# A change to a kernel

A Trainium2 kernel in Tile for eight cores. Each change is traced through the code before it is run; then its result is given, and at the end why.

## The inputs

From the reference program:

~~~python
kernel_name = 'mk_vit_tower_d1_tok_img512_r4_b5b8f3'
~~~

The reference program's inputs, by name, type and shape, before any split over the cores:

~~~text
x: bfloat16 [64, 112, 112, 3]
L0_tok_conv_w: bfloat16 [16, 16, 15, 128]
L0_tok_conv_b: bfloat16 [128]
L0_tok_gamma: bfloat16 [128]
L0_tok_beta: bfloat16 [128]
L0_tok_dense_w: bfloat16 [128, 128]
L0_tok_dense_b: bfloat16 [128]
L0_attn_gamma: bfloat16 [128]
L0_attn_w_qkv: bfloat16 [128, 1536]
L0_attn_w_out: bfloat16 [512, 128]
L0_ffn_Wg: bfloat16 [128, 8]
L0_ffn_W1: bfloat16 [8, 128, 512]
L0_ffn_b1: bfloat16 [8, 512]
L0_ffn_W2: bfloat16 [8, 512, 128]
L0_ffn_b2: bfloat16 [8, 128]
~~~

## The kernel

This version passes the check below. Lines that stand in the diff are not repeated here, as marked.

~~~python
import numpy as np
import ml_dtypes
import concourse.tile as tile
from concourse import mybir
ACT = mybir.ActivationFunctionType
ALU = mybir.AluOpType
AX = mybir.AxisListType
BF = mybir.dt.bfloat16
F32 = mybir.dt.float32
NIMG, GRID, D = 8, 7, 128
NT = GRID * GRID
TOK = NIMG * NT
NP = 4
PT = 2 * NT
W = 336
def input_shard_spec():
    return {"x": (("core_a", "core_b", "hbm"), None, None, None)}
def _bf(a):
    return np.asarray(a, dtype=np.float32).astype(ml_dtypes.bfloat16)
def _consts():
    def k(a, b):
        return a * 16 + b
    shift = np.zeros((128, 7, 128), np.float32)
    for a in range(8):
        for b in range(16):
            m = k(a, b)
            shift[m, 0, m] = 1
            if b + 1 < 16:
                shift[k(a, b + 1), 1, m] = 1
            if b - 1 >= 0:
                shift[k(a, b - 1), 2, m] = 1
            if a + 1 < 8:
                shift[k(a + 1, b), 3, m] = 1
            if a - 1 >= 0:
                shift[k(a - 1, b), 4, m] = 1
    for b in range(16):
        shift[k(0, b), 5, k(7, b)] = 1
        shift[k(7, b), 6, k(0, b)] = 1
    bord = np.zeros((128, 4, 32), np.float32)
    for b in range(16):
        bord[k(0, b), 0, b] = 1
        bord[k(7, b), 1, b] = 1
    for a in range(8):
# ... lines 44 to 61 stand in the diff
            for r in range(32):
                q = r if H == 0 else 24 + r
                ok = (q % 7 != 0) if g == 0 else (q % 7 != 6)
                mask[64 * H + 32 * g + r, 0] = 1.0 if ok else 0.0
    onehot = np.zeros((64, 8, 64), np.float32)
    for h in range(8):
        onehot[h, h, :] = 1.0
    oh = np.zeros((128, 512), np.float32)
    oh[0:64] = onehot.reshape(64, 512)
    oh[64:128] = onehot.reshape(64, 512)
# ... lines 72 to 77 stand in the diff
    wide_d = nc.inline_tensor(wide_np, name="c_wide")
    cs_d = nc.inline_tensor(cs_np, name="c_cs")
    mask_d = nc.inline_tensor(mask_np, name="c_mask")
    out = outs[0]
    with (
        tc.sbuf_pool(name="const", bufs=1) as cp,
# ... lines 84 to 170 stand in the diff
                mm = [(bm[0], chan(0, 3)) if g == 0 else (bm[1], chan(1, 4)),
                      (bm[2], chan(g, 1)), (bm[3], chan(g, 2))]
                for i, (l, r) in enumerate(mm):
# ... lines 174 to 380 stand in the diff
            dd = wp.tile([PT, 1], F32, name="dd")
            nc.vector.tensor_tensor(dd[:], m8[:, 1:2], m8[:, 0:1], op=ALU.subtract)
            th = wp.tile([PT, 1], F32, name="th")
            nc.scalar.activation(th[:], dd[:], ACT.Tanh, scale=0.5)
# ... lines 385 to 419 stand in the diff
~~~

## The check

Each version is built for the chip and then run in the instruction-level simulator with its race detector on. The run must end, and the outputs must be finite and agree with the reference within bounds. A version can fail by a data race, a semaphore race, a deadlock, NaN or inf, wrong values, a read of memory that it has not written, or a refusal by the build. The simulator fills memory that was never written with NaN and refuses most reads of bytes that still belong to an earlier tile. Tile gives a tile its slot at its first write; tiles of one tag take their slots in the order in which the code first writes them, while other ready work may be reordered; a deadlock over slots is found when the kernel is built.

## Change 1, to the kernel above

~~~diff
--- before.py
+++ after.py
@@ -44,18 +44,18 @@
         bord[k(a, 0), 2, 16 + a] = 1
         bord[k(a, 15), 3, 24 + a] = 1
     cen = np.eye(128) - 1.0 / 128
-    wide = np.concatenate([shift.reshape(128, -1), bord.reshape(128, -1), cen], axis=1)
+    drop = np.eye(128)
+    drop[127, :] = -1.0
+    drop[127, 127] = 0.0
+    wide = np.concatenate([shift.reshape(128, -1), bord.reshape(128, -1), cen, drop], axis=1)
     pos = np.arange(NT, dtype=np.float64)
     inv = 1.0 / 10000.0 ** (np.arange(0, 64, 2, dtype=np.float64) / 64)
     fr = np.repeat(pos[:, None] * inv[None, :], 2, axis=-1)
     cos, sin = np.cos(fr).T, np.sin(fr).T
-    cs = np.zeros((128, 2, 2, PT), np.float32)
+    cs = np.zeros((128, 2, 4, NT), np.float32)
     for h in range(2):
-        for i in range(2):
-            cs[64 * h:64 * h + 64, 0, 0, NT * i:NT * i + NT] = cos * 0.125
-            cs[64 * h:64 * h + 64, 0, 1, NT * i:NT * i + NT] = sin * 0.125
-            cs[64 * h:64 * h + 64, 1, 0, NT * i:NT * i + NT] = cos
-            cs[64 * h:64 * h + 64, 1, 1, NT * i:NT * i + NT] = sin
+        cs[64 * h:64 * h + 64, 0] = cos[:, None, :]
+        cs[64 * h:64 * h + 64, 1] = sin[:, None, :]
     mask = np.zeros((128, 1), np.float32)
     for H in range(2):
         for g in range(2):
@@ -72,6 +72,7 @@
     return _bf(wide), _bf(np.concatenate([cs.reshape(128, -1), oh], axis=1)), mask
 def kernel(tc: tile.TileContext, ins: dict, outs: list) -> None:
     nc = tc.nc
+    HT = 2 * PT
     pre = "L0_"
     x, conv_w = ins["x"], ins[pre + "tok_conv_w"]
     wide_np, cs_np, mask_np = _consts()
@@ -84,87 +85,146 @@
         tc.sbuf_pool(name="work", bufs=2) as wp,
         tc.psum_pool(name="ps", bufs=1) as pp,
     ):
-        wide = cp.tile([128, 7 * 128 + 128 + 128], BF, name="wide")
+        def mmt(shape, name, dt=F32):
+            return pp.tile(shape, dt, name=name, tag="mm", bufs=3)
+        def big(shape, name, dt=F32):
+            return pp.tile(shape, dt, name=name, tag="u", bufs=2)
+        warm = cp.tile([128, 512], BF, name="warm")
+        nc.vector.memset(warm[:], 0.0)
+        X = cp.tile([128, 10, W], BF, name="X")
+        nc.vector.memset(X[0:32, 0, :], 0.0)
+        nc.vector.memset(X[96:128, 0, :], 0.0)
+        xq = x[:, :, :, :].rearrange("i h w c -> (i h) (w c)").rearrange("(q r) c -> q r c", r=16)
+        wide = cp.tile([128, 10 * 128], BF, name="wide")
         nc.sync.dma_start(out=wide[:], in_=wide_d[:, :])
+        for H in range(2):
+            q0 = 24 * H
+            nc.scalar.dma_start(out=X[64 * H:64 * H + 32, 1:9, :], in_=xq[q0:q0 + 32, 0:8, :])
+            nc.sync.dma_start(out=X[64 * H + 32:64 * H + 64, 1:9, :], in_=xq[q0:q0 + 32, 8:16, :])
+        nc.gpsimd.dma_start(out=X[1:32, 0, :], in_=xq[0:31, 15, :])
+        nc.gpsimd.dma_start(out=X[64:96, 0, :], in_=xq[23:55, 15, :])
+        nc.gpsimd.dma_start(out=X[32:64, 0, :], in_=xq[1:33, 0, :])
+        nc.gpsimd.dma_start(out=X[96:127, 0, :], in_=xq[25:56, 0, :])
+        mask = cp.tile([128, 1], F32, name="mask")
+        nc.gpsimd.dma_start(out=mask[:], in_=mask_d[:, :])
         wn = cp.tile([128, 2, 1920], BF, name="wn")
         cw = conv_w[:, :, :, :].rearrange("(h a) b c d -> (a b) h (c d)", h=2)
-        X = cp.tile([128, 10, W], BF, name="X")
-        xr = x[:, :, :, :].rearrange("i h w c -> (i h) (w c)")
-        def xrows(q0, nq, r0, nr):
-            a = xr[16 * q0 + r0:16 * q0 + r0 + nr, :]
-            return bass_rows(xr, q0, nq, r0, nr)
-        def bass_rows(ap, q0, nq, r0, nr):
-            base = 16 * q0 + r0
-            full = ap.rearrange("(q r) c -> q r c", r=16)
-            s = r0
-            if 0 <= s and s + nr <= 16:
-                return full[q0:q0 + nq, s:s + nr, :]
-            raise ValueError
-        nc.sync.dma_start(out=wn[:, 0, :], in_=cw[:, 0, :])
-        nc.scalar.dma_start(out=wn[:, 1, :], in_=cw[:, 1, :])
-        nc.vector.memset(X[0:32, 0, :], 0.0)
-        nc.vector.memset(X[96:128, 0, :], 0.0)
-        for H in range(2):
-            q0 = 24 * H
-            nc.sync.dma_start(out=X[64 * H:64 * H + 32, 1:9, :], in_=bass_rows(xr, q0, 32, 0, 8))
-            nc.scalar.dma_start(out=X[64 * H + 32:64 * H + 64, 1:9, :], in_=bass_rows(xr, q0, 32, 8, 8))
-        nc.gpsimd.dma_start(out=X[1:32, 0, :], in_=bass_rows(xr, 0, 31, 15, 1)[:, 0, :])
-        nc.gpsimd.dma_start(out=X[64:96, 0, :], in_=bass_rows(xr, 23, 32, 15, 1)[:, 0, :])
-        nc.gpsimd.dma_start(out=X[32:64, 0, :], in_=bass_rows(xr, 1, 32, 0, 1)[:, 0, :])
-        nc.gpsimd.dma_start(out=X[96:127, 0, :], in_=bass_rows(xr, 25, 31, 0, 1)[:, 0, :])
-        mask = cp.tile([128, 1], F32, name="mask")
-        nc.gpsimd.dma_start(out=mask[:], in_=mask_d[:, :])
-        csoh = cp.tile([128, 2 * 2 * PT + 512], BF, name="csoh")
-        nc.sync.dma_start(out=csoh[:], in_=cs_d[:, :])
-        CS = csoh[:, 0:4 * PT].rearrange("p (k r t) -> p k r t", k=2, r=2)
-        OH = csoh[:, 4 * PT:].rearrange("p (h m) -> p h m", h=8)
-        def col(name, src, dt=BF, n=128):
+        for s in range(5):
+            eng = nc.scalar if s % 2 == 0 else nc.sync
+            eng.dma_start(out=wn[:, :, 384 * s:384 * s + 384], in_=cw[:, :, 384 * s:384 * s + 384])
+        def col(name, src, dt=BF):
             t = cp.tile([128, 1], dt, name=name)
             nc.gpsimd.dma_start(out=t[:], in_=src)
             return t
         cb_c = col("cb_c", ins[pre + "tok_conv_b"][:].unsqueeze(1))
         ga_c = col("ga_c", ins[pre + "tok_gamma"][:].unsqueeze(1))
         be_c = col("be_c", ins[pre + "tok_beta"][:].unsqueeze(1))
-        gq_c = col("gq_c", ins[pre + "attn_gamma"][:].unsqueeze(1))
         dw = cp.tile([128, 128], BF, name="dw")
         nc.sync.dma_start(out=dw[:], in_=ins[pre + "tok_dense_w"][:, :])
+        wq = cp.tile([128, 1536], BF, name="wq")
+        nc.scalar.dma_start(out=wq[:], in_=ins[pre + "attn_w_qkv"][:, :])
+        csoh = cp.tile([128, 2 * HT + 512], BF, name="csoh")
+        nc.sync.dma_start(out=csoh[:], in_=cs_d[:, :])
+        OH = csoh[:, 2 * HT:].rearrange("p (h m) -> p h m", h=8)
         db = cp.tile([1, 128], BF, name="db")
         nc.gpsimd.dma_start(out=db[:], in_=ins[pre + "tok_dense_b"][:].unsqueeze(0))
-        wq = cp.tile([128, 1536], BF, name="wq")
-        nc.sync.dma_start(out=wq[:], in_=ins[pre + "attn_w_qkv"][:, :])
+        gq_c = col("gq_c", ins[pre + "attn_gamma"][:].unsqueeze(1))
+        w1n = cp.tile([128, 8, 512], BF, name="w1n")
+        w1 = cp.tile([128, 8, 512], BF, name="w1")
+        w1s = ins[pre + "ffn_W1"][:, :, :].rearrange("e d f -> d e f")
+        nc.sync.dma_start(out=w1n[:, 0:4], in_=w1s[:, 0:4])
         wo = cp.tile([128, 4, 128], BF, name="wo")
-        nc.scalar.dma_start(out=wo[:], in_=ins[pre + "attn_w_out"][:, :].rearrange("(m p) d -> p m d", p=128))
+        nc.sync.dma_start(out=wo[:], in_=ins[pre + "attn_w_out"][:, :].rearrange("(m p) d -> p m d", p=128))
+        nc.sync.dma_start(out=w1n[:, 4:8], in_=w1s[:, 4:8])
         wg = cp.tile([128, 8], BF, name="wg")
         nc.gpsimd.dma_start(out=wg[:], in_=ins[pre + "ffn_Wg"][:, :])
         b2 = cp.tile([8, 128], BF, name="b2")
         nc.gpsimd.dma_start(out=b2[:], in_=ins[pre + "ffn_b2"][:, :])
-        w1n = cp.tile([128, 8, 512], BF, name="w1n")
-        nc.sync.dma_start(out=w1n[:], in_=ins[pre + "ffn_W1"][:, :, :].rearrange("e d f -> d e f"))
-        w1l = cp.tile([128, 8, 512], BF, name="w1l")
-        nc.sync.dma_start(out=w1l[0:127], in_=ins[pre + "ffn_W1"][:, 127, :].partition_broadcast(127))
-        w2 = cp.tile([128, 32, 128], BF, name="w2")
-        nc.sync.dma_start(
-            out=w2[:], in_=ins[pre + "ffn_W2"][:, :, :].rearrange("e (k p) d -> p (e k) d", p=128))
+        nc.gpsimd.dma_start(
+            out=w1[127:128].rearrange("p e f -> p (e f)"),
+            in_=ins[pre + "ffn_b1"][:, :].rearrange("e f -> (e f)").unsqueeze(0))
+        w2 = cp.tile([128, 8, 2, 256], BF, name="w2")
+        w2s = ins[pre + "ffn_W2"][:, :, :].rearrange("e (h p k) d -> p e h (k d)", h=2, k=2)
+        nc.sync.dma_start(out=w2[:, 0:4], in_=w2s[:, 0:4])
+        nc.sync.dma_start(out=w2[:, 4:8], in_=w2s[:, 4:8])
         ident = wide[:, 0:128]
         sh = [wide[:, 128 * i:128 * i + 128] for i in range(7)]
         bm = [wide[:, 896 + 32 * i:896 + 32 * i + 32] for i in range(4)]
         cen = wide[:, 1024:1152]
+        drop = wide[:, 1152:1280]
+        XB = cp.tile([128, 7, 3, 32], BF, name="XB")
+        nc.gpsimd.memset(XB[:], 0.0)
+        ones = cp.tile([128, 128], BF, name="ones")
+        nc.gpsimd.memset(ones[:], 1.0)
+        twos = cp.tile([8, 128], BF, name="twos")
+        nc.gpsimd.memset(twos[:], 2.0)
+        mhalf = cp.tile([128, 2], F32, name="mhalf")
+        nc.gpsimd.memset(mhalf[:], -0.5)
+        xnT, qk, mT, wi, va, EX = [], [], [], [], [], []
+        for H in range(2):
+            t = cp.tile([128, 212], BF, name=f"xnT{H}")
+            nc.gpsimd.memset(t[:, HT:], 0.0)
+            xnT.append(t)
+            t = cp.tile([128, 8, 212], BF, name=f"qk{H}")
+            nc.gpsimd.memset(t[:, :, HT:], 0.0)
+            qk.append(t)
+        for p in range(NP):
+            t = cp.tile([128, 128], BF, name=f"mT{p}")
+            nc.gpsimd.memset(t[:], 0.0)
+            mT.append(t)
+            t = cp.tile([PT, 2, 128], BF, name=f"wi{p}")
+            nc.gpsimd.memset(t[:, :, 127:128], 1.0)
+            wi.append(t)
+            t = cp.tile([128, 8, 65], BF, name=f"v{p}")
+            nc.gpsimd.memset(t[:, :, 64:65], 1.0)
+            va.append(t)
+            t = cp.tile([128, 2, 212], BF, name=f"ex{p}")
+            nc.gpsimd.memset(t[:, :, HT:], 1.0)
+            EX.append(t)
+        ps = big([128, 512], "ps_warm")
+        for i in range(9):
+            nc.tensor.matmul(ps[:], lhsT=warm[:, 0:128], rhs=warm[:], start=True, stop=True)
+        XJ = cp.tile([128, 7, 8, 48], BF, name="XJ")
+        xm = X[:, 1:9, :].rearrange("p a (j e) -> p j a e", j=7)
+        nc.vector.tensor_copy(XJ[:, 0:4], xm[:, 0:4])
+        nc.vector.tensor_copy(XJ[:, 4:7], xm[:, 4:7])
+        nc.vector.tensor_scalar(
+            XB[:, :, :, 0:16], X[:, 0, :].rearrange("p (j b c) -> p j c b", j=7, b=16),
+            mask[:, 0:1], None, op0=ALU.mult)
+        xj = XJ[:].rearrange("p j a (b c) -> p a j b c", c=3)
+        for c in range(3):
+            nc.gpsimd.tensor_copy(XB[:, 1:7, c, 16:24], xj[:, :, 0:6, 15, c].rearrange("p a j -> p j a"))
+            nc.gpsimd.tensor_copy(XB[:, 0:6, c, 24:32], xj[:, :, 1:7, 0, c].rearrange("p a j -> p j a"))
+        XT = cp.tile([128, 4, 7, 128], BF, name="XT")
+        for kt in range(4):
+            rows = 128 if kt < 3 else 96
+            tp = big([128, 7, 128], "ps_xt", BF)
+            for j in range(7):
+                src = (XJ[:, j].rearrange("p a (b c) -> p (a b) c", c=3)[:, :, kt] if kt < 3
+                       else XB[:, j].rearrange("p c b -> p (c b)"))
+                nc.tensor.transpose(tp[0:rows, j, :], src, ident)
+            if kt % 2 == 0:
+                nc.vector.tensor_copy(XT[0:rows, kt], tp[0:rows])
+            else:
+                nc.scalar.copy(XT[0:rows, kt], tp[0:rows])
         def chan(h, s):
             return wn[:, h, 384 * s:384 * s + 384]
         we = cp.tile([128, 2, 3, 128], BF, name="we")
-        for h in range(2):
-            ps = pp.tile([128, 384], F32, name="ps_we", tag="mm", bufs=3)
-            mm = [(sh[0], chan(h, 0)), (sh[1], chan(h, 1)), (sh[2], chan(h, 2)),
-                  (sh[3], chan(h, 3)), (sh[4], chan(h, 4)),
-                  (sh[5], chan(1, 3)) if h == 0 else (sh[6], chan(0, 4))]
-            for i, (l, r) in enumerate(mm):
-                nc.tensor.matmul(ps[:], lhsT=l, rhs=r, start=(i == 0), stop=(i == 5))
-            if h == 0:
-                nc.scalar.copy(we[:, h].rearrange("p c d -> p (c d)"), ps[:])
-            else:
-                nc.vector.tensor_copy(we[:, h].rearrange("p c d -> p (c d)"), ps[:])
+        psw = [mmt([128, 384], f"ps_we{h}") for h in range(2)]
+        for s in range(5):
+            for h in range(2):
+                mm = [(sh[s], chan(h, s))]
+                if h == 0 and s == 3:
+                    mm.append((sh[5], chan(1, 3)))
+                if h == 1 and s == 4:
+                    mm.append((sh[6], chan(0, 4)))
+                for i, (l, r) in enumerate(mm):
+                    nc.tensor.matmul(psw[h][:], lhsT=l, rhs=r, start=(s == 0 and i == 0),
+                                     stop=(s == 4 and i == len(mm) - 1))
+        nc.scalar.copy(we[:, 0].rearrange("p c d -> p (c d)"), psw[0][:])
+        nc.vector.tensor_copy(we[:, 1].rearrange("p c d -> p (c d)"), psw[1][:])
         wb = cp.tile([96, 2, 128], BF, name="wb")
-        ps = pp.tile([128, 2, 128], F32, name="ps_wb", tag="mm", bufs=3)
+        ps = mmt([128, 2, 128], "ps_wb")
         for g in range(2):
             for c in range(3):
                 o = ps[32 * c:32 * c + 32, g, :]
@@ -174,207 +234,183 @@
                     nc.tensor.matmul(o, lhsT=l, rhs=r[:, 128 * c:128 * c + 128],
                                      start=(i == 0), stop=(i == 2), tile_position=(0, 32 * c))
         nc.vector.tensor_copy(wb[:], ps[0:96])
-        XB = cp.tile([128, 7, 3, 32], BF, name="XB")
-        nc.gpsimd.memset(XB[:], 0.0)
-        nc.vector.tensor_scalar(
-            XB[:, :, :, 0:16], X[:, 0, :].rearrange("p (j b c) -> p j c b", j=7, b=16),
-            mask[:, 0:1], None, op0=ALU.mult)
-        XJ = cp.tile([128, 7, 8, 48], BF, name="XJ")
-        xm = X[:, 1:9, :].rearrange("p a (j e) -> p j a e", j=7)
-        nc.vector.tensor_copy(XJ[:, 0:4], xm[:, 0:4])
-        nc.scalar.copy(XJ[:, 4:7], xm[:, 4:7])
-        xj = XJ[:].rearrange("p j a (b c) -> p a j b c", c=3)
-        for c in range(3):
-            nc.gpsimd.tensor_copy(XB[:, 1:7, c, 16:24], xj[:, :, 0:6, 15, c].rearrange("p a j -> p j a"))
-            nc.gpsimd.tensor_copy(XB[:, 0:6, c, 24:32], xj[:, :, 1:7, 0, c].rearrange("p a j -> p j a"))
-        XT = cp.tile([128, 8, TOK], BF, name="XT")
-        for kt in range(4):
-            rows = 128 if kt < 3 else 96
-            tp = pp.tile([128, 7, 128], BF, name="ps_xt", tag="tp", bufs=2)
-            for j in range(7):
-                src = XJ[:, j].rearrange("p a (b c) -> p (a b) c", c=3)[:, :, kt] if kt < 3 else XB[:, j].rearrange("p c b -> p (c b)")
-                nc.tensor.transpose(tp[0:rows, j, :], src, ident)
-            for H in range(2):
-                v = tp[0:rows, :, 64 * H:64 * H + 64].rearrange("p j (g q) -> p g j q", g=2)
-                v = v[:, :, :, 4 * H:4 * H + 28]
-                for g in range(2):
-                    ki = g * 3 + kt if kt < 3 else 6 + g
-                    o = XT[0:rows, ki, 196 * H:196 * H + 196].rearrange("p (q j) -> p j q", j=7)
-                    if (kt + g) % 2 == 0:
-                        nc.vector.tensor_copy(o, v[:, g])
-                    else:
-                        nc.scalar.copy(o, v[:, g])
+        yT = cp.tile([128, TOK], BF, name="yT")
+        ysq = cp.tile([128, TOK], BF, name="ysq")
+        for H in range(2):
+            ps = mmt([128, 196], "ps_y")
+            for n, kt in enumerate((0, 1, 2, 4, 5, 6, 3, 7)):
+                g, c = kt // 4, kt % 4
+                a = 68 * H + 32 * g
+                if c < 3:
+                    l, r = we[:, g, c, :], XT[:, c, :, a:a + 28]
+                else:
+                    l, r = wb[:, g, :], XT[0:96, 3, :, a:a + 28]
+                nc.tensor.matmul(ps[:], lhsT=l, rhs=r.rearrange("p j q -> p q j"), start=(n == 0), stop=(n == 7))
+            sl = slice(196 * H, 196 * H + 196)
+            nc.vector.tensor_scalar(yT[:, sl], ps[:], cb_c[:, 0:1], None, op0=ALU.add)
+            nc.scalar.activation(ysq[:, sl], ps[:], ACT.Square, bias=cb_c[:, 0:1])
         gd = cp.tile([128, 128], BF, name="gd")
         nc.gpsimd.tensor_scalar(gd[:], dw[:], ga_c[:, 0:1], None, op0=ALU.mult)
         gc = cp.tile([128, 129], BF, name="gc")
-        ps = pp.tile([128, 128], F32, name="ps_gc", tag="mm", bufs=3)
+        ps = mmt([128, 128], "ps_gc")
         nc.tensor.matmul(ps[:], lhsT=cen, rhs=gd[:], start=True, stop=True)
         nc.vector.tensor_copy(gc[:, 0:128], ps[:])
         nc.vector.memset(gc[:, 128:129], 1.0 / 128)
-        ones = cp.tile([128, 128], BF, name="ones")
-        nc.gpsimd.memset(ones[:], 1.0)
         beb = cp.tile([128, 128], BF, name="beb")
         nc.gpsimd.tensor_scalar(beb[:], ones[:], be_c[:, 0:1], None, op0=ALU.mult)
-        ps = pp.tile([128, 128], F32, name="ps_bias", tag="mm", bufs=3)
+        ps = mmt([128, 128], "ps_bias")
         nc.tensor.matmul(ps[:], lhsT=beb[:], rhs=dw[:], start=True, stop=False)
         nc.tensor.matmul(ps[:], lhsT=ones[0:1, :], rhs=db[:], start=False, stop=True)
         biasB = cp.tile([128, 128], F32, name="biasB")
         nc.vector.tensor_copy(biasB[:], ps[:])
-        twos = cp.tile([8, 128], BF, name="twos")
-        nc.gpsimd.memset(twos[:], 2.0)
-        ps = pp.tile([128, 128], F32, name="ps_b2", tag="mm", bufs=3)
+        wr = cp.tile([128, 512, 2], BF, name="wr")
+        wv2 = wq[:, 0:1024].rearrange("p (i two) -> p i two", two=2)
+        nc.vector.tensor_scalar(wr[:, :, 0], wv2[:, :, 1], -1.0, None, op0=ALU.mult)
+        nc.vector.tensor_copy(wr[:, :, 1], wv2[:, :, 0])
+        wrf = wr[:].rearrange("p i two -> p (i two)")
+        ps = mmt([128, 128], "ps_b2")
         nc.tensor.matmul(ps[:], lhsT=twos[:], rhs=b2[:], start=True, stop=True)
         b2B = cp.tile([128, 128], F32, name="b2B")
         nc.vector.tensor_copy(b2B[:], ps[:])
-        wp_q = cp.tile([128, 1536], BF, name="wp_q")
-        nc.vector.tensor_scalar(wp_q[:], wq[:], gq_c[:, 0:1], None, op0=ALU.mult)
-        wr = cp.tile([128, 512, 2], BF, name="wr")
-        wv2 = wp_q[:, 0:1024].rearrange("p (i two) -> p i two", two=2)
-        nc.gpsimd.tensor_scalar(wr[:, :, 0], wv2[:, :, 1], -1.0, None, op0=ALU.mult)
-        nc.gpsimd.tensor_copy(wr[:, :, 1], wv2[:, :, 0])
-        wrf = wr[:].rearrange("p i two -> p (i two)")
-        w1 = cp.tile([128, 8, 512], BF, name="w1")
-        for e in range(8):
-            nc.gpsimd.tensor_tensor(w1[0:127, e], w1n[0:127, e], w1l[0:127, e], op=ALU.subtract)
-        nc.gpsimd.dma_start(
-            out=w1[127:128].rearrange("p e f -> p (e f)"),
-            in_=ins[pre + "ffn_b1"][:, :].rearrange("e f -> (e f)").unsqueeze(0))
-        w1f = w1[:].rearrange("p e f -> p (e f)")
-        mhalf = cp.tile([128, 1], F32, name="mhalf")
-        nc.gpsimd.memset(mhalf[:], -0.5)
         res = cp.tile([PT, NP, 128], BF, name="res")
-        yT = cp.tile([128, TOK], BF, name="yT")
-        ysq = cp.tile([128, TOK], BF, name="ysq")
-        for H in range(2):
-            ps = pp.tile([128, 196], F32, name="ps_y", tag="mm", bufs=3)
-            for kt in range(8):
-                if kt < 6:
-                    l = we[:, kt // 3, kt % 3, :]
-                    r = XT[:, kt, 196 * H:196 * H + 196]
-                else:
-                    l, r = wb[:, kt - 6, :], XT[0:96, kt, 196 * H:196 * H + 196]
-                nc.tensor.matmul(ps[:], lhsT=l, rhs=r, start=(kt == 0), stop=(kt == 7))
-            sl = slice(196 * H, 196 * H + 196)
-            nc.vector.tensor_scalar(yT[:, sl], ps[:], cb_c[:, 0:1], None, op0=ALU.add)
-            nc.gpsimd.tensor_tensor(ysq[:, sl], yT[:, sl], yT[:, sl], op=ALU.mult)
-        def ln_scale(v_ap, eps, floor, tag):
-            t = wp.tile([PT, 1], F32, name="lnv_" + tag)
-            s = wp.tile([PT, 1], F32, name="lns_" + tag)
-            if floor:
-                nc.vector.tensor_scalar(t[:], v_ap, eps, 1e-16 / 128, op0=ALU.add, op1=ALU.mult)
-                nc.vector.tensor_tensor(t[:], t[:], v_ap, op=ALU.max)
-            else:
-                nc.vector.tensor_scalar(t[:], v_ap, eps, None, op0=ALU.add)
-            nc.gpsimd.tensor_tensor(s[:], t[:], mhalf[0:PT, :], op=ALU.pow)
+        def rsq(t, tag):
+            n = t.shape[1]
+            s = wp.tile([PT, n], F32, name="lns_" + tag)
+            nc.gpsimd.tensor_tensor(s[:], t[:], mhalf[0:PT, 0:n], op=ALU.pow)
             return s
-        def ln_stats(h, tag):
-            st = wp.tile([PT, 6], F32, name="bst_" + tag)
-            mv = wp.tile([PT, 2], F32, name="bmv_" + tag)
-            nc.vector.bn_stats(st[:], h[:])
-            nc.vector.bn_aggr(mv[:], st[:])
-            return mv
-        for p in range(NP):
-            ts = slice(PT * p, PT * p + PT)
-            ps = pp.tile([128, 132], F32, name="ps_h0", tag="mm", bufs=3)
-            nc.tensor.matmul(ps[0:PT, 0:129], lhsT=yT[:, ts], rhs=gc[:], start=True, stop=True)
-            nc.tensor.matmul(ps[0:PT, 129:130], lhsT=ysq[:, ts], rhs=gc[:, 128:129], start=True, stop=True)
-            st = wp.tile([PT, 2], F32, name="st1")
-            nc.vector.tensor_copy(st[:], ps[0:PT, 128:130])
-            va = wp.tile([PT, 1], F32, name="va1")
-            nc.vector.tensor_tensor(va[:], st[:, 0:1], st[:, 0:1], op=ALU.mult)
-            nc.vector.tensor_tensor(va[:], st[:, 1:2], va[:], op=ALU.subtract)
-            s1 = ln_scale(va[:], 1e-3, False, "a")
-            h0 = wp.tile([PT, 128], F32, name="h0")
-            nc.vector.scalar_tensor_tensor(h0[:], ps[0:PT, 0:128], s1[:, 0:1], biasB[0:PT, :],
-                                           op0=ALU.mult, op1=ALU.add)
-            mv = ln_stats(h0, "b")
-            s2 = ln_scale(mv[:, 1:2], 1e-5, True, "b")
-            xn = wp.tile([PT, 128], BF, name="xn")
-            nc.vector.tensor_scalar(xn[:], h0[:], mv[:, 0:1], s2[:, 0:1], op0=ALU.subtract, op1=ALU.mult)
-            tp = pp.tile([128, PT], BF, name="ps_xn", tag="tp", bufs=2)
-            nc.tensor.transpose(tp[:], xn[:], ident[0:PT, 0:PT])
-            xnT = wp.tile([128, 128], BF, name="xnT")
-            nc.gpsimd.memset(xnT[:, PT:], 0.0)
-            nc.vector.tensor_copy(xnT[:, 0:PT], tp[:])
-            qk = wp.tile([128, 8, 128], BF, name="qk")
-            nc.gpsimd.memset(qk[:, :, PT:], 0.0)
-            for b in range(4):
-                ps = pp.tile([128, 2, 2, PT], F32, name="ps_qk", tag="mm", bufs=3)
+        H0, H1, WT = {}, {}, {}
+        def norm(H):
+            ps = mmt([128, 2, 132], "ps_h0")
+            for j in range(2):
+                ts = slice(PT * (2 * H + j), PT * (2 * H + j) + PT)
+                nc.tensor.matmul(ps[0:PT, j, 0:129], lhsT=yT[:, ts], rhs=gc[:], start=True, stop=True)
+                nc.tensor.matmul(ps[0:PT, j, 129:130], lhsT=ysq[:, ts], rhs=gc[:, 128:129], start=True, stop=True)
+            st = wp.tile([PT, 2, 2], F32, name="st1")
+            nc.vector.tensor_copy(st[:], ps[0:PT, :, 128:130])
+            nv = wp.tile([PT, 2], F32, name="nv1")
+            nc.vector.tensor_tensor(nv[:], st[:, :, 0], st[:, :, 0], op=ALU.mult)
+            nc.vector.scalar_tensor_tensor(nv[:], st[:, :, 1], 1e-3, nv[:], op0=ALU.add, op1=ALU.subtract)
+            s1 = rsq(nv, "a")
+            h0 = wp.tile([PT, 2, 128], F32, name="h0")
+            mv = wp.tile([PT, 2, 2], F32, name="bmv_b")
+            for j in range(2):
+                nc.vector.scalar_tensor_tensor(h0[:, j], ps[0:PT, j, 0:128], s1[:, j:j + 1], biasB[0:PT, :],
+                                               op0=ALU.mult, op1=ALU.add)
+                H0[2 * H + j] = h0[:, j]
+            for j in range(2):
+                bs = wp.tile([PT, 6], F32, name="bst_b")
+                nc.vector.bn_stats(bs[:], h0[:, j])
+                nc.vector.bn_aggr(mv[:, j], bs[:])
+            t = wp.tile([PT, 2], F32, name="lnv_b")
+            nc.vector.tensor_scalar(t[:], mv[:, :, 1], 1e-5, 1e-16 / 128, op0=ALU.add, op1=ALU.mult)
+            nc.vector.tensor_tensor(t[:], t[:], mv[:, :, 1], op=ALU.max)
+            s2 = rsq(t, "b")
+            xn = wp.tile([PT, 2, 128], BF, name="xn")
+            tp = mmt([128, 2, PT], "ps_xn", BF)
+            for j in range(2):
+                nc.vector.tensor_scalar(xn[:, j], h0[:, j], mv[:, j, 0:1], s2[:, j:j + 1],
+                                        op0=ALU.subtract, op1=ALU.mult)
+                nc.tensor.transpose(tp[:, j], xn[:, j], ident[0:PT, 0:PT])
+            nc.vector.tensor_scalar(xnT[H][:, 0:HT], tp[:].rearrange("p j t -> p (j t)"), gq_c[:, 0:1], None,
+                                    op0=ALU.mult)
+        def project(H):
+            for b in (0, 2, 1, 3):
+                ps = big([128, 2, 512], "ps_qk")
                 for i in range(2):
                     m = 2 * b + i
-                    for r, wt in enumerate((wp_q, None)):
-                        l = wp_q[:, 128 * m:128 * m + 128] if r == 0 else wrf[:, 128 * m:128 * m + 128]
-                        nc.tensor.matmul(ps[:, i, r, :], lhsT=l, rhs=xnT[:, 0:PT], start=True, stop=True)
-                tm = wp.tile([128, 2, 2, PT], BF, name="tm", bufs=3)
-                cs = CS[:, b // 2].rearrange("p r t -> p (r t)").unsqueeze(1).to_broadcast([128, 2, 2 * PT])
-                nc.vector.tensor_tensor(tm[:].rearrange("p i r t -> p i (r t)"),
-                                        ps[:].rearrange("p i r t -> p i (r t)"), cs, op=ALU.mult)
-                nc.gpsimd.tensor_tensor(qk[:, 2 * b:2 * b + 2, 0:PT], tm[:, :, 0, :], tm[:, :, 1, :], op=ALU.add)
-            ps = pp.tile([128, 512], F32, name="ps_v", tag="mm", bufs=3)
-            for i in range(2):
-                nc.tensor.matmul(ps[64 * i:64 * i + 64, :], lhsT=xnT[:, NT * i:NT * i + 64],
-                                 rhs=wp_q[:, 1024:1536], start=True, stop=True, tile_position=(0, 64 * i))
-            v = wp.tile([128, 512], BF, name="v")
-            nc.scalar.copy(v[:], ps[:])
-            mx = wp.tile([128, 2, 4], BF, name="mx")
+                    for r in range(2):
+                        l = wq[:, 128 * m:128 * m + 128] if r == 0 else wrf[:, 128 * m:128 * m + 128]
+                        nc.tensor.matmul(ps[:, i, HT * r:HT * r + HT], lhsT=l, rhs=xnT[H][:, 0:HT],
+                                         start=True, stop=True)
+                tm = wp.tile([128, 2, 2, HT], BF, name="tm", bufs=4)
+                cs = csoh[:, 0:2 * HT].unsqueeze(1).to_broadcast([128, 2, 2 * HT])
+                src = ps[:, :, 0:2 * HT]
+                if (b, H) not in ((0, 0), (3, 0), (3, 1)):
+                    raw = wp.tile([128, 2, 2 * HT], BF, name="raw", bufs=3)
+                    nc.scalar.copy(raw[:], src)
+                    src = raw[:]
+                nc.vector.tensor_tensor(tm[:].rearrange("p i r t -> p i (r t)"), src, cs, op=ALU.mult)
+                eng = nc.vector if b == 3 else nc.gpsimd
+                eng.tensor_tensor(qk[H][:, 2 * b:2 * b + 2, 0:HT], tm[:, :, 0, :], tm[:, :, 1, :], op=ALU.add)
+            for j in range(2):
+                ps = mmt([128, 512], "ps_v")
+                for i in range(2):
+                    t0 = PT * j + NT * i
+                    nc.tensor.matmul(ps[64 * i:64 * i + 64, :], lhsT=xnT[H][:, t0:t0 + 64],
+                                     rhs=wq[:, 1024:1536], start=True, stop=True, tile_position=(0, 64 * i))
+                nc.scalar.copy(va[2 * H + j][:, :, 0:64], ps[:].rearrange("p (h d) -> p h d", h=8))
+        def scores(p):
+            H, t0 = p // 2, PT * (p % 2)
+            mx = wp.tile([128, 8], BF, name="mx")
             for r in range(2):
-                ps = pp.tile([128, 4, NT], F32, name="ps_s", tag="mm", bufs=3)
-                for i in range(2):
-                    for m in range(4):
-                        q = qk[64 * r:64 * r + 64, m, NT * i:NT * i + 64]
-                        k = qk[64 * r:64 * r + 64, 4 + m, NT * i:NT * i + NT]
+                ps = mmt([128, 4, NT], "ps_s")
+                for m in range(4):
+                    for i in range(2):
+                        a = t0 + NT * i
+                        q = qk[H][64 * r:64 * r + 64, m, a:a + 64]
+                        k = qk[H][64 * r:64 * r + 64, 4 + m, a:a + NT]
                         nc.tensor.matmul(ps[64 * i:64 * i + 64, m, :], lhsT=q, rhs=k, start=True, stop=True,
                                          tile_position=(64 * r, 64 * i))
-                nc.vector.tensor_reduce(mx[:, r, :], ps[:], axis=AX.X, op=ALU.max, negate=True)
-            tp = pp.tile([128, 128], BF, name="ps_mx", tag="tp", bufs=2)
-            nc.tensor.transpose(tp[0:8, :], mx[:].rearrange("p r m -> p (r m)"), ident)
-            mT = wp.tile([128, 128], BF, name="mT")
-            nc.gpsimd.memset(mT[:], 0.0)
-            nc.vector.tensor_copy(mT[0:8, :], tp[0:8, :])
-            nc.vector.tensor_copy(mT[64:72, :], tp[0:8, :])
-            ex = wp.tile([128, 2, 4, NT], BF, name="ex")
+                nc.vector.tensor_reduce(mx[:, 4 * r:4 * r + 4], ps[:], axis=AX.X, op=ALU.max, negate=True)
+            tp = mmt([128, 128], "ps_mx", BF)
+            nc.tensor.transpose(tp[0:8, :], mx[:], ident)
+            nc.vector.tensor_copy(mT[p][0:8, :], tp[0:8, :])
+            nc.vector.tensor_copy(mT[p][64:72, :], tp[0:8, :])
             for r in range(2):
-                ps = pp.tile([128, 4, NT], F32, name="ps_st", tag="mm", bufs=3)
-                for i in range(2):
-                    for m in range(4):
-                        q = qk[64 * r:64 * r + 64, m, NT * i:NT * i + NT]
-                        k = qk[64 * r:64 * r + 64, 4 + m, NT * i:NT * i + 64]
+                ps = mmt([128, 4, NT], "ps_st")
+                for m in range(4):
+                    for i in range(2):
+                        a = t0 + NT * i
+                        q = qk[H][64 * r:64 * r + 64, m, a:a + NT]
+                        k = qk[H][64 * r:64 * r + 64, 4 + m, a:a + 64]
                         o = ps[64 * i:64 * i + 64, m, :]
                         nc.tensor.matmul(o, lhsT=k, rhs=q, start=True, stop=False, tile_position=(64 * r, 64 * i))
                         nc.tensor.matmul(o, lhsT=OH[64 * r:64 * r + 64, 4 * r + m, :],
-                                         rhs=mT[64 * r:64 * r + 64, 64 * i:64 * i + NT],
+                                         rhs=mT[p][64 * r:64 * r + 64, 64 * i:64 * i + NT],
                                          start=False, stop=True, tile_position=(64 * r, 64 * i))
-                nc.scalar.activation(ex[:, r], ps[:], ACT.Exp)
-            oT = wp.tile([128, 4, PT], BF, name="oT")
-            for i in range(2):
-                ps = pp.tile([128, 2, 4, NT], F32, name="ps_o", tag="mm", bufs=3)
-                kp = slice(64 * i, 64 * i + NT)
-                for m in range(4):
-                    for r in range(2):
-                        e = ex[kp, r, m, :]
-                        h = 2 * m + r
-                        nc.tensor.matmul(ps[64 * r:64 * r + 64, 0, m, :], lhsT=v[kp, 64 * h:64 * h + 64], rhs=e,
-                                         start=True, stop=True, tile_position=(64 * i, 64 * r))
-                        nc.tensor.matmul(ps[64 * r:64 * r + 64, 1, m, :], lhsT=ones[kp, 0:64], rhs=e,
-                                         start=True, stop=True, tile_position=(64 * i, 64 * r))
-                rc = wp.tile([128, 4, NT], F32, name="rc")
-                nc.vector.reciprocal(rc[:], ps[:, 1])
-                nc.vector.tensor_tensor(oT[:, :, NT * i:NT * i + NT], ps[:, 0], rc[:], op=ALU.mult)
-            ps = pp.tile([128, 128], F32, name="ps_h1", tag="mm", bufs=3)
+                nc.scalar.activation(EX[p][:, r, 0:HT], ps[:].rearrange("p m t -> p (m t)"), ACT.Exp, scale=0.125)
+        def attend(p):
+            h0, ex = H0[p], EX[p]
+            rc = wp.tile([128, 2, 4], F32, name="rc")
+            o = wp.tile([128, 8, 64], BF, name="o")
+            for f in range(2):
+                ps = mmt([128, 4, 65], "ps_o")
+                for hh in range(4):
+                    h = 4 * f + hh
+                    m, r = h // 2, h % 2
+                    for i in range(2):
+                        kp = slice(64 * i, 64 * i + NT)
+                        nc.tensor.matmul(ps[64 * i:64 * i + 64, hh, :], lhsT=ex[kp, r, NT * m:NT * m + 64],
+                                         rhs=va[p][kp, h, :], start=True, stop=True, tile_position=(64 * i, 64 * i))
+                nc.vector.reciprocal(rc[:, f], ps[:, :, 64])
+                nc.vector.tensor_tensor(o[:, 4 * f:4 * f + 4], ps[:, :, 0:64],
+                                        rc[:, f].unsqueeze(2).to_broadcast([128, 4, 64]), op=ALU.mult)
+            tp = mmt([128, 4, 128], "ps_oT", BF)
             for m in range(4):
-                nc.tensor.matmul(ps[0:PT, :], lhsT=oT[:, m, :], rhs=wo[:, m, :], start=(m == 0), stop=(m == 3))
+                nc.tensor.transpose(tp[:, m], o[:, 2 * m:2 * m + 2].rearrange("p h d -> p (h d)"), ident)
+            oT = wp.tile([128, 4, 2, NT], BF, name="oT")
+            nc.vector.tensor_copy(oT[:], tp[:].rearrange("p m (i q) -> p m i q", i=2)[:, :, :, 0:NT])
+            ps = mmt([128, 128], "ps_h1")
+            for m in range(4):
+                nc.tensor.matmul(ps[0:PT, :], lhsT=oT[:, m].rearrange("p i q -> p (i q)"), rhs=wo[:, m, :],
+                                 start=(m == 0), stop=(m == 3))
             h1 = wp.tile([PT, 128], F32, name="h1", bufs=4)
-            nc.vector.tensor_tensor(h1[:], ps[0:PT, :], h0[:], op=ALU.add)
-            mv = ln_stats(h1, "c")
-            s3 = ln_scale(mv[:, 1:2], 1e-5, False, "c")
+            nc.vector.tensor_tensor(h1[:], ps[0:PT, :], h0, op=ALU.add)
+            mv = wp.tile([PT, 2], F32, name="bmv_c")
+            bs = wp.tile([PT, 6], F32, name="bst_c")
+            nc.vector.bn_stats(bs[:], h1[:])
+            nc.vector.bn_aggr(mv[:], bs[:])
+            t = wp.tile([PT, 1], F32, name="lnv_c")
+            nc.vector.tensor_scalar(t[:], mv[:, 1:2], 1e-5, None, op0=ALU.add)
+            s3 = rsq(t, "c")
             x2 = wp.tile([PT, 128], BF, name="x2")
             nc.vector.tensor_scalar(x2[:], h1[:], mv[:, 0:1], s3[:, 0:1], op0=ALU.subtract, op1=ALU.mult)
             nc.gpsimd.tensor_tensor(h1[:], h1[:], b2B[0:PT, :], op=ALU.add)
-            tp = pp.tile([128, PT], BF, name="ps_x2", tag="tp", bufs=2)
+            tp = mmt([128, PT], "ps_x2", BF)
             nc.tensor.transpose(tp[:], x2[:], ident[0:PT, 0:PT])
             x2T = wp.tile([128, PT], BF, name="x2T")
             nc.vector.tensor_copy(x2T[:], tp[:])
-            ps = pp.tile([128, 8], F32, name="ps_lg", tag="mm", bufs=3)
+            ps = mmt([128, 8], "ps_lg")
             nc.tensor.matmul(ps[0:PT, :], lhsT=x2T[:], rhs=wg[:], start=True, stop=True)
             m8 = wp.tile([PT, 8], F32, name="m8")
             nc.vector.max(m8[:], ps[0:PT, :])
@@ -385,35 +421,82 @@
             pr = wp.tile([PT, 2], F32, name="pr")
             nc.vector.tensor_scalar(pr[:, 0:1], th[:], -0.5, 0.5, op0=ALU.mult, op1=ALU.add)
             nc.vector.tensor_scalar(pr[:, 1:2], th[:], 0.5, 0.5, op0=ALU.mult, op1=ALU.add)
-            wi = wp.tile([PT, 2, 128], BF, name="wi")
-            nc.gpsimd.memset(wi[:, :, 127:128], 1.0)
-            tp = pp.tile([128, 2, 128], BF, name="ps_wi", tag="tp", bufs=2)
+            tp = mmt([128, 2, 128], "ps_wi", BF)
             for i in range(2):
-                nc.vector.tensor_scalar(wi[:, i, 0:127], x2[:, 0:127], pr[:, i:i + 1], None, op0=ALU.mult)
-                nc.tensor.transpose(tp[:, i, 0:PT], wi[:, i, :], ident[0:PT, 0:PT])
-            wT = wp.tile([128, 2, PT], BF, name="wT")
+                nc.vector.tensor_scalar(wi[p][:, i, 0:127], x2[:, 0:127], pr[:, i:i + 1], None, op0=ALU.mult)
+                nc.tensor.transpose(tp[:, i, 0:PT], wi[p][:, i, :], ident[0:PT, 0:PT])
+            wT = wp.tile([128, 2, PT], BF, name="wT", bufs=4)
             nc.vector.tensor_copy(wT[:], tp[:, :, 0:PT])
+            H1[p] = h1
+            WT[p] = wT
+        def ffn(p):
+            last = p == NP - 1
             acc = pp.tile([128, 128], F32, name="ps_acc", tag="acc", bufs=1)
-            for f in range(16):
-                u = pp.tile([128, 2, 2, PT], F32, name="ps_u", tag="u", bufs=2)
-                for s in range(2):
-                    ft = 2 * f + s
-                    nc.tensor.matmul(u[:, s].rearrange("p i t -> p (i t)"), lhsT=w1f[:, 128 * ft:128 * ft + 128],
-                                     rhs=wT[:].rearrange("p i t -> p (i t)"), start=True, stop=True)
-                g = wp.tile([128, 2, 2, PT], BF, name="g", bufs=3)
-                nc.scalar.activation(g[:].rearrange("p s i t -> p (s i t)"),
-                                     u[:].rearrange("p s i t -> p (s i t)"), ACT.Gelu)
-                for s in range(2):
-                    ft = 2 * f + s
-                    for i in range(2):
-                        nc.tensor.matmul(acc[0:PT, :], lhsT=g[:, s, i, :], rhs=w2[:, ft, :],
-                                         start=(ft == 0 and i == 0), stop=(ft == 31 and i == 1))
-            nc.vector.tensor_tensor(res[:, p, :], acc[0:PT, :], h1[:], op=ALU.add)
-        every = cp.tile([PT, 8, NP * 128], BF, name="every")
-        with tc.collective(replica_groups=[list(range(8))], shared_outs=[every[:]], sems=1) as cc:
-            (recv,) = cc.sems
-            inc = cc.remote_dma_broadcast_einops(
-                every[:], res[:].rearrange("p c d -> p (c d)"), remote_sem=recv, repeat="R p f -> S p R f")
-            cc.wait_inc(recv, inc, acquire=[every[:]])
-        o = out[:, :, :].rearrange("b n d -> (b n) d").rearrange("(r c p) d -> p (r c) d", p=PT, c=NP)
-        nc.sync.dma_start(out=o, in_=every[:].rearrange("p r (c d) -> p (r c) d", c=NP))
+            rhs = WT[p][:].rearrange("p i t -> p (i t)")
+            for e in range(8):
+                u = big([128, 2, 512], "ps_u")
+                for s in range(4):
+                    hh, k = s // 2, s % 2
+                    nc.tensor.matmul(u[:, hh, 2 * PT * k:2 * PT * k + 2 * PT],
+                                     lhsT=w1[:, e, 256 * hh + k:256 * hh + 256:2], rhs=rhs, start=True, stop=True)
+                g = wp.tile([128, 2, 2, 2, PT], BF, name="g", bufs=4)
+                nc.scalar.activation(g[:].rearrange("p h k i t -> p h (k i t)"), u[:, :, 0:4 * PT], ACT.Gelu)
+                n = 2
+                if e % 8 in (1, 4, 6) or e % 8 in (0, 3):
+                    gs = wp.tile([128, 2, 2, 1, PT], BF, name="gs", bufs=4)
+                    eng = nc.gpsimd if e % 8 in (1, 4, 6) and not (last and e == 6) else nc.vector
+                    gv = g[:].rearrange("p h k i t -> p (h k) i t")
+                    eng.tensor_tensor(gs[:].rearrange("p h k i t -> p (h k i) t"), gv[:, :, 0], gv[:, :, 1],
+                                      op=ALU.add)
+                    g, n = gs, 1
+                for s in range(4):
+                    hh, k = s // 2, s % 2
+                    w = w2[:, e, hh, 128 * k:128 * k + 128]
+                    for i in range(n):
+                        first, stop = e == 0 and s == 0 and i == 0, e == 7 and s == 3 and i == n - 1
+                        if last:
+                            nc.tensor.matmul(acc[0:PT, :], lhsT=g[:, hh, k, i, :], rhs=w, start=first, stop=stop)
+                        else:
+                            nc.tensor.matmul(acc[:, 0:PT], lhsT=w, rhs=g[:, hh, k, i, :], start=first, stop=stop)
+            if last:
+                nc.vector.tensor_tensor(res[:, p, :], acc[0:PT, :], H1[p][:], op=ALU.add)
+            else:
+                aT = wp.tile([128, PT], BF, name="aT")
+                nc.vector.tensor_copy(aT[:], acc[:, 0:PT])
+                tp = mmt([128, 128], "ps_aT", BF)
+                nc.tensor.transpose(tp[0:PT, :], aT[:], ident)
+                nc.vector.tensor_tensor(res[:, p, :], tp[0:PT, :], H1[p][:], op=ALU.add)
+        def gather(p0, p1):
+            n = p1 - p0
+            every = cp.tile([PT, 8, n * 128], BF, name=f"every{p0}")
+            with tc.collective(replica_groups=[list(range(8))], shared_outs=[every[:]], sems=1) as cc:
+                (recv,) = cc.sems
+                inc = cc.remote_dma_broadcast_einops(
+                    every[:], res[:, p0:p1, :].rearrange("p c d -> p (c d)"), remote_sem=recv,
+                    repeat="R p f -> S p R f")
+                cc.wait_inc(recv, inc, acquire=[every[:]])
+            o = out[:, :, :].rearrange("b n d -> (b n) d").rearrange("(r c p) d -> p r c d", p=PT, c=NP)
+            for r in range(0, 8, 4):
+                eng = nc.sync if r == 0 else nc.scalar
+                for c in range(n):
+                    eng.dma_start(out=o[:, r:r + 4, p0 + c, :], in_=every[:, r:r + 4, 128 * c:128 * c + 128])
+        norm(0)
+        norm(1)
+        project(0)
+        scores(0)
+        scores(1)
+        project(1)
+        attend(0)
+        scores(2)
+        scores(3)
+        for e in range(8):
+            ps = mmt([128, 512], "ps_w1")
+            nc.tensor.matmul(ps[:], lhsT=drop, rhs=w1n[:, e], start=True, stop=True)
+            nc.scalar.copy(w1[0:127, e], ps[0:127])
+        for p in range(1, NP):
+            attend(p)
+        for p in range(NP):
+            ffn(p)
+            if p == 2:
+                gather(0, 3)
+        gather(3, 4)
~~~

### Trace

**Step 1. Hunks in order.**
- Constants: `wide` gains `drop` (7·128+128+128+128 = 1280 columns); `cs` becomes (128,2,4,49), unscaled.
- `kernel`: `HT = 196`; helpers `mmt` (tag "mm", 3) and `big` (tag "u", 2); the "tp" tag goes.
- Loads are reordered; pads are memset once in `cp` tiles; a warm-up matmul is added; `XT` keeps raw transposes; `we` groups interleave.
- `ysq` comes from ScalarE Square; `norm`, `project`, `scores`, `attend` and `ffn` are functions; `w1` comes from a `drop` matmul; `w2` is permuted.
- The gather splits in two.

**Step 2. PSUM banks.** The largest "mm" tile is `[128, 512]` F32, 2048 B, one bank, times 3. "u" is `[128, 2, 512]` F32, 4096 B, two banks, times 2. "acc" takes one. The sum is 3+4+1 = 8, exactly PSUM.

Can "mm" deadlock? `psw` holds two slots; its next user is `ps_wb`, the third. In `norm`, `ps_h0` and `ps_xn` are live together, two slots. In `attend` each `ps_o` is drained before its successor needs its slot. No place needs a fourth slot while three wait on it.

**Step 3. Names in `cp` (bufs=1).** Could `t = cp.tile(..., name=f"xnT{H}")` share a slot through the variable name? The helper `col`, in the passing code, made several live tiles as `t` with distinct `name`s in this pool, so tiles go by `name`. `xnT0`, `qk1` and `ex3` are separate.

In `wp`, `h0` has 2 buffers and two writes (H = 0, 1), read until `attend(3)`. `h1` and `wT` have 4 buffers for four values held until `ffn`. These counts fit.

**Step 4. Loads.** `xq` has 896/16 = 56 rows. `xq[25:56, 0, :]` is 31 rows into `X[96:127]`. Partitions 0 and 127 of row 0 stay zero from the memsets. `wn` arrives in five slices covering 1920 columns. `csoh` is 392+512 = 904 columns, and `cs` flattens to 2·4·49 = 392. All agree.

**Step 5. `we` accumulation.** For h=0 the start is at s=0, the extra `sh[5]` at s=3, the stop at s=4, i=0. For h=1 the stop is at s=4, i=1. The two groups interleave, but in separate tiles and hence banks, so no start clears the other group's bits.

**Step 6. `ps_y`.** a = 68H+32g; at H=1, g=1 it is 100, and 100+28 = 128, the end. The old slice was 64H+32g with offset 4H, the same. `XT[0:96, 3]` has its 96 rows written at kt=3. The moving operand is [128,28,7], or [96,28,7] for `XT[0:96, 3]`, 196 elements per partition, against a 2-D output of 196; the free order q-major, j-minor matches the old `(q j)`. Whether the builder objects to unequal ranks is not shown; strides are ordinary for an access pattern.

`nc.scalar.activation(ysq[:, sl], ps[:], ACT.Square, bias=cb_c[:, 0:1])` takes a bf16 [128,1] bias. The Trainium skill's activation page allows a per-partition pointer bias but does not limit its dtype. This remains a small build risk.

**Step 7. `norm`.** `(st1 + 1e-3) - mean²` is variance plus eps. `ps_h0` rows are 132 wide, with columns 128 and 129 the two moments. Each matmul there is a whole group on its own columns, so bit clearing harms nothing. `xnT` takes gamma per input channel, which replaces the scaled weights for q, k and v alike.

**Step 8. `project`.** For each i, r=0 fills columns 0..195 and r=1 196..391 of one bank; `src = ps[:, :, 0:2 * HT]` reads only those. The factors are cos over the first 196 and sin over the next, matching `wrf`. `raw` is fully written before use. Pads: the greatest slice is 98+49+64 = 211, below 212, for `xnT`, `qk` and `EX`; columns 196..211 are memset. No unwritten byte is met.

**Step 9. `scores`.** The q scale 0.125 moved to `ACT.Exp, scale=0.125`; the negated maximum is added before that scale, so exp(0.125(s−max)) is right. `mx[:, 4r+m]` agrees with `OH[..., 4 * r + m, :]`. In `ps_st`, each start is followed at once by its own accumulate; the other i uses other quadrants. Both i share row tile 64r.

**Step 10. `attend`.** Head h = 4f+hh, m = h//2, r = h%2. At f=1, hh=3: h=7, m=3, r=1, `ex` columns 147..210. Each output is 64 queries by 65, column 64 being the sum from the ones column. Query rows 49..63 come from a neighbouring head or from pad ones, so the sums stay positive and `reciprocal` is finite. `oT` drops those rows. `wo` rows 128m+64(h%2)+d agree.

Does `tile_position=(64 * i, 64 * i)` race? i=0 and i=1 are different row tiles writing one bank, on partitions 0..63 and 64..127. The PSUM page of the Trainium skill quotes a vendor guide forbidding different row tiles in one bank at once, yet its measurement of the error is for one bank × quadrant, and pairs of different engines on different quadrants ran clean. Here the quadrants never meet. The measured case is not reached, though a detector that works by bank would object. This is the most exposed access.

**Step 11. `w1`.** Column m<127 of `drop` gives w1n[m] − w1n[127]. Rows 0..126 are written from `ps`, row 127 by DMA. Eight trips cover all experts before `ffn(0)`.

**Step 12. `ffn`.** `256 * hh + k:256 * hh + 256:2` yields 128 columns, f = 256hh+2p+k; `w2` is `(h p k)`, the same f. `u` uses 392 of 512 columns per bank. At e=0 n=1, start at s=0, i=0; at e=5 n=2; at e=7 n=2, stop at s=3, i=1. Only one group is open in acc's bank. `gs` sums the two routes before a shared weight, valid by linearity. GpSimd operands there are in SBUF.

For p<3, acc is [d, t], cast to bf16, transposed into bf16 PSUM (input dtype kept) and added to `H1`. One more bf16 rounding is small beside the bf16 `res`.

**Step 13. Gathers.** `gather(0, 3)` reads `res[:, 0:3]` and lands in `every0` [98,8,384]; `gather(3, 4)` uses `every3`. `ffn(3)` writes `res[:, 3]`, disjoint bytes. The output slices o[:, r:r+4, p0+c] cover c = 0..3 once, r = 0..7 once. Each collective requests its own `sems=1` and acquires its own tile. Whether the builder reuses a semaphore number across them, and with what ordering, is not visible.

**Step 14. Forecast.** No certain fault appears. The open points are the two row tiles in `ps_o`'s bank, the bf16 Square bias, the unequal matmul ranks, and the semaphores of the two gathers. The riskiest access is `ps_o`; `ps[64 * i:64 * i + 64, hh, :]` closes it by keeping the row tiles on separate quadrants. A pass is forecast.

Verdict before the run: it passes the check (chance of passing: 72 in 100).

### Result

The version passed the check.

## Why change 1 passed

A near version read memory that it had not written, or went out of bounds:

~~~text
concourse.bass_interp.WorkerFailure: Worker process crashed during simulation: 1 (exit code 1), 2 (exit code 1), 3 (exit code 1), 4 (exit code 1), 5 (exit code 1), 6 (exit code 1), 7 (exit code 1), 8 (exit code 1)
Worker 1 raised RuntimeError: Attempt to read data for psum tensor ps_o_621 (id: 40) accessed memory that's potentially conflicting with
- ps_h0_337 (line 89, id: 14)
- ps_st_555 (line 89, id: 33)
~~~

From that version to this one:

~~~diff
--- before.py
+++ after.py
@@ -161,5 +161,5 @@
         mhalf = cp.tile([128, 2], F32, name="mhalf")
         nc.gpsimd.memset(mhalf[:], -0.5)
-        xnT, qk, mT, wi, va = [], [], [], [], []
+        xnT, qk, mT, wi, va, EX = [], [], [], [], [], []
         for H in range(2):
             t = cp.tile([128, 212], BF, name=f"xnT{H}")
@@ -179,4 +179,7 @@
             nc.gpsimd.memset(t[:, :, 64:65], 1.0)
             va.append(t)
+            t = cp.tile([128, 2, 212], BF, name=f"ex{p}")
+            nc.gpsimd.memset(t[:, :, HT:], 1.0)
+            EX.append(t)
         ps = big([128, 512], "ps_warm")
         for i in range(9):
@@ -276,5 +279,5 @@
             nc.gpsimd.tensor_tensor(s[:], t[:], mhalf[0:PT, 0:n], op=ALU.pow)
             return s
-        H0, H1, WT, EX = {}, {}, {}, {}
+        H0, H1, WT = {}, {}, {}
         def norm(H):
             ps = mmt([128, 2, 132], "ps_h0")
@@ -354,5 +357,4 @@
             nc.vector.tensor_copy(mT[p][0:8, :], tp[0:8, :])
             nc.vector.tensor_copy(mT[p][64:72, :], tp[0:8, :])
-            ex = wp.tile([128, 2, 4 * NT], BF, name="ex", bufs=4)
             for r in range(2):
                 ps = mmt([128, 4, NT], "ps_st")
@@ -367,6 +369,5 @@
                                          rhs=mT[p][64 * r:64 * r + 64, 64 * i:64 * i + NT],
                                          start=False, stop=True, tile_position=(64 * r, 64 * i))
-                nc.scalar.activation(ex[:, r], ps[:].rearrange("p m t -> p (m t)"), ACT.Exp, scale=0.125)
-            EX[p] = ex
+                nc.scalar.activation(EX[p][:, r, 0:HT], ps[:].rearrange("p m t -> p (m t)"), ACT.Exp, scale=0.125)
         def attend(p):
             h0, ex = H0[p], EX[p]
@@ -380,5 +381,5 @@
                     for i in range(2):
                         kp = slice(64 * i, 64 * i + NT)
-                        nc.tensor.matmul(ps[64 * i:64 * i + NT, hh, :], lhsT=ex[kp, r, NT * m:NT * m + NT],
+                        nc.tensor.matmul(ps[64 * i:64 * i + 64, hh, :], lhsT=ex[kp, r, NT * m:NT * m + 64],
                                          rhs=va[p][kp, h, :], start=True, stop=True, tile_position=(64 * i, 64 * i))
                 nc.vector.reciprocal(rc[:, f], ps[:, :, 64])
~~~

The easiest place to break was `ps_o` in `attend`. `nc.vector.reciprocal(rc[:, f], ps[:, :, 64])` and the multiply after it read all 128 partitions. The passing line writes `ps[64 * i:64 * i + 64, hh, :]` from `lhsT=ex[kp, r, NT * m:NT * m + 64]`, so i = 0 and 1 cover partitions 0..63 and 64..127.

The near version wrote `ps[64 * i:64 * i + NT, hh, :]`, 49 rows per half. Partitions 49..63 and 113..127 still held earlier tiles of tag "mm"; the message names `ps_h0_337` and `ps_st_555` against a read of `ps_o_621`. It does not name the instruction; likely it is the reciprocal, the first reader. The deciding rule, a refused read of bytes of an earlier tile, comes from the check and the message.

Widening alone would overrun: at m = 3 the slice is 147..210, while the old `ex` ended at 4·49 = 196 columns. So `EX` has 212 columns, its tail set by `nc.gpsimd.memset(t[:, :, HT:], 1.0)`. For m < 3 the 15 extra rows are the next m's exponentials, for m = 3 ones, so the sums are usable, and `oT` drops those rows with `[:, :, :, 0:NT]`.

On a chip. No chip run of this version is shown, and a pass in the simulator leaves that open.

The trace in hindsight. One detail is false and does no harm: step 2 has `ps_h0` and `ps_xn` of one `norm` call live together, but the first transpose into `ps_xn` needs `s2`, which needs both halves of `h0`, so the last read of that `ps_h0` comes before it. Step 10 decided it: it gave each `ps_o` output 64 queries, traced "Query rows 49..63" to a neighbouring head or the pad, and saw `oT` drop them. Step 8 supplied the bound, 98+49+64 = 211 below 212. Step 14 ranked the two row tiles in one bank as the riskiest access; the near run shows that row coverage of the same tile was the tighter point. The pass settles, for the checker only, the bf16 Square bias, the unequal ranks in `ps_y`, the `ps_o` row tiles, and the semaphores of the two gathers that step 13 left open as unseen builder behaviour. Step 2's claim that no fourth "mm" slot is needed rested on a few sampled places; the build confirms it.

To carry over. When matmuls fill a reused PSUM slot in partition blocks and a later instruction reads the whole tile, check that each lhsT width covers its block, and that the widened operand slice stays inside its tile on written columns.
